# A change to a kernel

A Trainium2 kernel in raw Bass. Each change is traced through the code before it is run; then its result is given, and at the end why.

## The inputs

From the reference program:

~~~python
kernel_name = 'mk_rec_standalone_d1_rec_r8_06926e'
_drawn_inputs = setup_inputs
def setup_inputs(seed: int=0):
    np.random.seed(seed)
    _w = jnp.asarray
    def _rec_inputs():
        import jax
        import jax.numpy as jnp
        _rk = jax.random.key(seed)
        r_inputs = -0.000292821 + 1.00034 * jax.random.normal(jax.random.fold_in(_rk, 1), (1024, 32, 64), jnp.float32)
        return r_inputs
    r_inputs = _rec_inputs()
    def _L0_rec_setup():
        import jax, jax.numpy as jnp
        import numpy as np
        B, F_SIZE, DIM = (256, 32, 64)
        LAYER_SIZES = (128, 128)
        def _cin_forward(inputs, Ws, bs):
            batch, _, dim = inputs.shape
            x0 = inputs
            h = inputs
            finals = []
            n_layers = len(Ws)
            for i in range(n_layers):
                H = h.shape[1]
                M = x0.shape[1]
                z = jnp.einsum('bhd,bmd->bhmd', h, x0).reshape(batch, H * M, dim)
                out = jnp.einsum('bcd,oc->bod', z, Ws[i]) + bs[i][None, :, None]
                out = jax.nn.relu(out)
                size = Ws[i].shape[0]
                if i != n_layers - 1:
                    h = out[:, :size // 2, :]
                    finals.append(out[:, size // 2:, :])
                else:
                    finals.append(out)
            result = jnp.concatenate(finals, axis=1)
            return jnp.sum(result, axis=-1)
        key = jax.random.key(seed)
        k1, k2, k3 = jax.random.split(key, 3)
        inputs = jax.random.normal(k1, (B, F_SIZE, DIM), dtype=jnp.float32)
        W0 = jax.random.normal(k2, (128, F_SIZE * F_SIZE), dtype=jnp.float32) * 0.03
        b0 = jnp.zeros((128,), dtype=jnp.float32)
        W1 = jax.random.normal(k3, (128, 64 * F_SIZE), dtype=jnp.float32) * 0.03
        b1 = jnp.zeros((128,), dtype=jnp.float32)
        return {'inputs': inputs, 'W0': W0, 'b0': b0, 'W1': W1, 'b1': b1}
    _L0_rec_all = _L0_rec_setup()
    _L0_rec_in = {k: v for k, v in _L0_rec_all.items() if k in ('W0', 'b0', 'W1', 'b1')}
    del _L0_rec_all
    return {'r_inputs': r_inputs, 'L0_rec_W0': _L0_rec_in['W0'], 'L0_rec_b0': _L0_rec_in['b0'], 'L0_rec_W1': _L0_rec_in['W1'], 'L0_rec_b1': _L0_rec_in['b1']}
def setup_inputs(seed=0):
    import zlib
    import numpy as np
    out = dict(_drawn_inputs(seed))
    spreads = {'L0_rec_b0': (0.0, 0.1), 'L0_rec_b1': (0.0, 0.1)}
    factors = {}
    for name, (base, spread) in spreads.items():
        noise = np.random.default_rng([zlib.crc32(name.encode()), seed]).standard_normal(out[name].shape)
        drawn = base * np.exp(spread * noise) if base else spread * noise
        out[name] = jnp.asarray(drawn.astype(out[name].dtype))
    for name, factor in factors.items():
        out[name] = (out[name] * factor).astype(out[name].dtype)
    return out
~~~

## The kernel

This version passes the check below.

~~~python
from contextlib import ExitStack
import concourse.bass as bass
from concourse import mybir
F32 = mybir.dt.float32
F32R = mybir.dt.float32r
ALU = mybir.AluOpType
ACT = mybir.ActivationFunctionType
AX_X = mybir.AxisListType.X
P = 128
N = 512
H = 64
DIM = 64
BPC = N // DIM
BODY = 4
LEAD = 3
RING = 4
GPC = 5
SLABS = (4, 4, 4, 4, 3)
BY_POOL = (3, 3, 3, 3, 1)
BY_DVE = (0, 0, 0, 0, 1)
SPLIT = tuple(p + d for p, d in zip(BY_POOL, BY_DVE))
assert SPLIT[0:4] == (3, 3, 3, 3)
PAIRS = 40
COPY1, COPY2, COPY3 = [(0, 0, 40)], [(40, 0, 24), (104, 24, 16)], [(64, 0, 40)]
def past(count, n):
    return not isinstance(count, int) or count >= n
def build(nc, fields, spread, w0, w0swap, w1, takes, b0, b1, outT):
    S = fields.shape[1]
    CHUNKS = S // N
    BATCH = S // DIM
    assert CHUNKS % BODY == 0 and (BODY * GPC) % RING == 0
    with ExitStack() as ctx:
        def sb(name, shape, dt=F32):
            return ctx.enter_context(nc.sbuf_tensor(name, shape, dt))
        def ps(name, shape):
            return ctx.enter_context(nc.psum_tensor(name, shape, F32))
        def sem(name):
            return ctx.enter_context(nc.semaphore(name))
        qv = sb("qv", [P, BODY, 5, N])
        au = sb("au", [P, 2, 2, N])
        z = sb("z", [P, RING, 4, N])
        zh = sb("zh", [P, RING, 4, N], F32R)
        zl = sb("zl", [P, RING, 4, N], F32R)
        pair_h = sb("pair_h", [P, 2, N], F32R)
        pair_l = sb("pair_l", [P, N], F32R)
        staged_w1 = z[:, RING - 2].rearrange("p s n -> p (s n)").rearrange("p (s o) -> p s o", o=P)
        staged = z[:, RING - 1].rearrange("p s n -> p (s n)").rearrange("p (s o) -> p s o", o=P)
        staged_w0, staged_w0swap = staged[:, 0:5], staged[:, 5:10]
        w0f = sb("w0f", [P, 5, P])
        w0h = sb("w0h", [P, 5, P], F32R)
        w0l = sb("w0l", [P, 5, P], F32R)
        wuv_low = sb("wuv_low", [P, P])
        wuv = sb("wuv", [P, P], F32R)
        w1f = sb("w1f", [P, 4, P])
        w1h = sb("w1h", [P, 16, P], F32R)
        w1l = sb("w1l", [P, 16, P], F32R)
        takes_sb = sb("takes_sb", [P, 2])
        b0_sb = sb("b0_sb", [P, 1])
        b1_sb = sb("b1_sb", [P, 1])
        h = sb("h", [H, 2, N])
        p_sb = sb("p_sb", [P, 2, 4, N])
        r1 = sb("r1", [P, N])
        sum0 = sb("sum0", [P, BATCH + BODY * BPC])
        sum1 = sb("sum1", [P, BATCH])
        p_ps = ps("p_ps", [P, 4, N])
        au_ps = ps("au_ps", [P, 2, N])
        out0 = ps("out0", [P, N])
        out1 = ps("out1", [P, N])
        w0_loaded = sem("w0_loaded")
        w1_loaded = sem("w1_loaded")
        qv_loaded = [sem(f"qv_loaded{s}") for s in range(BODY)]
        au_loaded = [sem(f"au_loaded{s}") for s in range(BODY)]
        w0f_ready = sem("w0f_ready")
        w0h_ready = sem("w0h_ready")
        w0l_ready = sem("w0l_ready")
        w1h_ready = sem("w1h_ready")
        w1l_ready = sem("w1l_ready")
        au_ready = sem("au_ready")
        z_ready = sem("z_ready")
        zh_ready = sem("zh_ready")
        zl_pool_ready = sem("zl_pool_ready")
        zl_dve_ready = sem("zl_dve_ready")
        pair_ready = sem("pair_ready")
        pair_h_ready = sem("pair_h_ready")
        pair_l_ready = sem("pair_l_ready")
        group_done = sem("group_done")
        layer0_done = sem("layer0_done")
        h_ready = sem("h_ready")
        p_spread = [sem(f"p_spread{s}") for s in range(2)]
        p_ready = sem("p_ready")
        r1_ready = sem("r1_ready")
        sum0_ready = sem("sum0_ready")
        sum1_ready = sem("sum1_ready")
        stored = sem("stored")
        block = ctx.enter_context(nc.Block())
        def is_last(c, n=1):
            return isinstance(c, int) and c >= CHUNKS - n
        def leads(c):
            return LEAD + (min(c, CHUNKS - LEAD) if isinstance(c, int) else c)
        def group1(c, j):
            return 4 * c + leads(c) + j
        def slot1(c, k, j):
            return (group1(c, j) if isinstance(c, int) else k * GPC + LEAD + j) % RING
        def group0(c):
            return c if isinstance(c, int) and c < LEAD else c * GPC + 4 - 4 * LEAD
        def slot0(c, k):
            return (group0(c) if isinstance(c, int) else k * GPC + 4 - 4 * LEAD) % RING
        def among1(c, j, slabs):
            has = [n > 0 for n in slabs]
            return leads(c) * has[4] + c * sum(has[:4]) + sum(has[:j + 1])
        def among0(c, slabs):
            has = [n > 0 for n in slabs]
            return (c + 1) * has[4] + (0 if isinstance(c, int) and c < LEAD else (c + 1 - LEAD) * sum(has[:4]))
        def run(eng, chunk):
            for k in range(BODY):
                chunk(k, k)
            with eng.Fori(BODY, CHUNKS - BODY, BODY) as base:
                for k in range(BODY):
                    chunk(base + k, k)
            for k in range(BODY):
                chunk(CHUNKS - BODY + k, k)
        def next_(k, n=1):
            return (k + n) % BODY
        @block.sync
        def _(sp):
            def load(c, k):
                if past(c, 2):
                    sp.wait_ge(au_ready, c - 1)
                sp.dma_start(au[:, k % 2], spread[0:2, :, bass.ds(c * N, N)].rearrange("a p n -> p a n")).then_inc(au_loaded[k], 16)
                if past(c, BODY):
                    sp.wait_ge(z_ready, (c - BODY) * GPC + LEAD + 4)
                sp.dma_start(qv[:, k, 0:4], bass.AP(fields.tensor, c * N, [[0, 16], [4 * S, 8], [S, 4], [1, N]])).then_inc(qv_loaded[k], 16)
                sp.dma_start(qv[:, k, 4], spread[2, :, bass.ds(c * N, N)]).then_inc(qv_loaded[k], 16)
            def spread_h(c, k):
                sp.wait_ge(h_ready, c + 1)
                for i in range(4):
                    sp.dma_start(p_sb[:, k % 2, i], h[i:H:4, k % 2].unsqueeze(1).to_broadcast([H // 4, 8, N])).then_inc(p_spread[k % 2], 16)
            def chunk(c, k):
                load(c, k)
                if past(c, 1):
                    spread_h(c - 1, next_(k, -1))
            sp.dma_start(staged_w0, w0).then_inc(w0_loaded, 16)
            sp.dma_start(staged_w0swap, w0swap).then_inc(w0_loaded, 16)
            run(sp, chunk)
            spread_h(CHUNKS - 1, BODY - 1)
            sp.wait_ge(sum0_ready, CHUNKS)
            sp.wait_ge(sum1_ready, CHUNKS)
            sp.dma_start(outT[0:64, :], sum0[H:P, 0:BATCH]).then_inc(stored, 16)
            sp.dma_start(outT[64:192, :], sum1[:, :]).then_inc(stored, 16)
            sp.wait_ge(stored, 32)
        @block.scalar
        def _(act):
            act.dma_start(takes_sb[:], takes).then_inc(w0_loaded, 16)
            act.dma_start(b0_sb[:], b0).then_inc(w0_loaded, 16)
            def fetch(c, k):
                act.wait_ge(au_loaded[k], 16 * (c // BODY + 1))
                if past(c, 1):
                    act.wait_ge(pair_l_ready, 2 * c)
                nc.scalar.activation(au_ps[:], au[:, k % 2], ACT.Copy).then_inc(au_ready, 1)
            def high(j, group, slot):
                if SPLIT[j]:
                    act.wait_ge(z_ready, group + 1)
                    nc.scalar.activation(zh[:, slot, 0:SPLIT[j]], z[:, slot, 0:SPLIT[j]], ACT.Copy).then_inc(zh_ready, 1)
            def high_pair(c):
                act.wait_ge(pair_ready, c + 1)
                if past(c, 1):
                    act.wait_ge(layer0_done, c)
                nc.scalar.activation(pair_h[:], au_ps[:], ACT.Copy).then_inc(pair_h_ready, 1)
            def relu_h(c, k):
                act.wait_ge(layer0_done, c + 1)
                nc.scalar.activation(h[:, k % 2], out0[0:H], ACT.Relu, bias=b0_sb[0:H]).then_inc(h_ready, 1)
            def fetch_p(c, k):
                act.wait_ge(p_spread[k % 2], 4 * 16 * (c // 2 + 1))
                if past(c, 1):
                    act.wait_ge(z_ready, group1(c - 1, 3) + 1)
                nc.scalar.activation(p_ps[:], p_sb[:, k % 2], ACT.Copy).then_inc(p_ready, 1)
            def sums0(c):
                for b in range(BPC):
                    row = out0[H:P, b * DIM:(b + 1) * DIM]
                    last = nc.scalar.activation(row, row, ACT.Relu, bias=b0_sb[H:P],
                                                accum_out=sum0[H:P, bass.ds(c * BPC + b, 1)])
                last.then_inc(sum0_ready, 1)
            def relu1(c):
                act.wait_ge(group_done, group1(c, 3) + 1)
                if past(c, 1):
                    act.wait_ge(sum1_ready, c)
                nc.scalar.activation(r1[:], out1[:], ACT.Relu, bias=b1_sb[:]).then_inc(r1_ready, 1)
            fetch(0, 0)
            act.wait_ge(w0f_ready, 1)
            nc.scalar.activation(w0h[:], w0f[:], ACT.Copy).then_inc(w0h_ready, 1)
            high(4, group0(0), slot0(0, 0))
            high_pair(0)
            act.wait_ge(w1_loaded, 3 * 16)
            nc.scalar.activation(w1h[:], staged_w1, ACT.Copy).then_inc(w1h_ready, 1)
            fetch(1, 1)
            high(4, group0(1), slot0(1, 1))
            relu_h(0, 0)
            sums0(0)
            high_pair(1)
            fetch_p(0, 0)
            fetch(2, 2)
            high(4, group0(2), slot0(2, 2))
            relu_h(1, 1)
            sums0(1)
            high_pair(2)
            def chunk(c, k):
                high(0, group1(c, 0), slot1(c, k, 0))
                if past(c, 1):
                    relu1(c - 1)
                high(1, group1(c, 1), slot1(c, k, 1))
                if not is_last(c, 2):
                    relu_h(c + 2, next_(k, 2))
                high(2, group1(c, 2), slot1(c, k, 2))
                if not is_last(c, LEAD):
                    fetch(c + LEAD, next_(k, LEAD))
                if not is_last(c, 2):
                    sums0(c + 2)
                if not is_last(c):
                    fetch_p(c + 1, next_(k))
                high(3, group1(c, 3), slot1(c, k, 3))
                if not is_last(c, LEAD):
                    high(4, group0(c + LEAD), slot0(c + LEAD, next_(k, LEAD)))
                    high_pair(c + LEAD)
            run(act, chunk)
            relu1(CHUNKS - 1)
        @block.gpsimd
        def _(pool):
            for dst, src in ((staged_w1, w1), (b1_sb[:], b1), (w1f[:], w1.rearrange("p (j i) o -> p j i o", i=4)[:, :, 3])):
                pool.dma_start(dst, src).then_inc(w1_loaded, 16)
            def low(j, highs, slot):
                if BY_POOL[j]:
                    pool.wait_ge(zh_ready, highs)
                    nc.gpsimd.tensor_tensor(zl[:, slot, 0:BY_POOL[j]], z[:, slot, 0:BY_POOL[j]],
                                            zh[:, slot, 0:BY_POOL[j]].bitcast(F32), ALU.subtract).then_inc(zl_pool_ready, 1)
            low(4, among0(0, SPLIT), slot0(0, 0))
            low(4, among0(1, SPLIT), slot0(1, 1))
            low(4, among0(2, SPLIT), slot0(2, 2))
            def chunk(c, k):
                for j in range(4):
                    low(j, among1(c, j, SPLIT), slot1(c, k, j))
                if not is_last(c, LEAD):
                    low(4, among0(c + LEAD, SPLIT), slot0(c + LEAD, next_(k, LEAD)))
            run(pool, chunk)
        @block.vector
        def _(dve):
            def products0(c, k):
                slot = slot0(c, k)
                dve.wait_ge(qv_loaded[k], 2 * 16 * (c // BODY + 1))
                dve.wait_ge(au_ready, c + 1)
                if past(c, LEAD):
                    dve.wait_ge(group_done, group0(c) - RING + 1)
                nc.vector.tensor_tensor(z[:, slot, 0:3], au_ps[:, 0].unsqueeze(1).to_broadcast([P, 3, N]), qv[:, k, 0:3], ALU.mult).then_inc(z_ready, 1)
            def products_pair(c, k):
                dve.wait_ge(z_ready, group0(c) + 1)
                nc.vector.tensor_tensor(au_ps[:], au_ps[:], qv[:, k, 3:5], ALU.mult).then_inc(pair_ready, 1)
            def products1(c, k, j):
                slot = slot1(c, k, j)
                if j == 0:
                    dve.wait_ge(p_ready, c + 1)
                if past(group1(c, j), RING):
                    dve.wait_ge(group_done, group1(c, j) - RING + 1)
                nc.vector.tensor_tensor(z[:, slot], p_ps[:], qv[:, k, j].unsqueeze(1).to_broadcast([P, 4, N]), ALU.mult).then_inc(z_ready, 1)
            def low(j, highs, slot):
                if BY_DVE[j]:
                    dve.wait_ge(zh_ready, highs)
                    some = slice(BY_POOL[j], SPLIT[j])
                    nc.vector.tensor_tensor(zl[:, slot, some], z[:, slot, some], zh[:, slot, some].bitcast(F32), ALU.subtract).then_inc(zl_dve_ready, 1)
            def low_pair(c):
                dve.wait_ge(pair_h_ready, c + 1)
                nc.vector.tensor_tensor(pair_h[64:64 + PAIRS, 1], au_ps[64:64 + PAIRS, 1], pair_h[64:64 + PAIRS, 1].bitcast(F32), ALU.subtract).then_inc(pair_l_ready, 1)
                nc.vector.tensor_tensor(pair_l[:], au_ps[:, 0], pair_h[:, 0].bitcast(F32), ALU.subtract).then_inc(pair_l_ready, 1)
            def sums1(c):
                dve.wait_ge(r1_ready, c + 1)
                nc.vector.tensor_reduce(sum1[:, bass.ds(c * BPC, BPC)], r1[:].rearrange("p (b d) -> p b d", d=DIM), AX_X, ALU.add).then_inc(sum1_ready, 1)
            dve.wait_ge(w0_loaded, 4 * 16)
            nc.vector.tensor_tensor(w0f[:], staged_w0, staged_w0swap, ALU.add).then_inc(w0f_ready, 1)
            products0(0, 0)
            products_pair(0, 0)
            dve.wait_ge(w0h_ready, 1)
            nc.vector.tensor_tensor(w0l[:], w0f[:], w0h[:].bitcast(F32), ALU.subtract).then_inc(w0l_ready, 1)
            dve.wait_ge(w0l_ready, 1)
            nc.vector.tensor_scalar(wuv_low[:], w0l[:, 4].bitcast(F32), takes_sb[:, 1:2], None, ALU.mult).then_inc(w0l_ready, 1)
            dve.wait_ge(w0l_ready, 2)
            nc.vector.scalar_tensor_tensor(wuv[:], w0h[:, 4].bitcast(F32), takes_sb[:, 0:1], wuv_low[:], ALU.mult, ALU.add).then_inc(w0l_ready, 1)
            low(4, among0(0, SPLIT), slot0(0, 0))
            low_pair(0)
            products0(1, 1)
            products_pair(1, 1)
            low(4, among0(1, SPLIT), slot0(1, 1))
            low_pair(1)
            dve.wait_ge(w1h_ready, 1)
            nc.vector.tensor_tensor(w1l[:], staged_w1, w1h[:].bitcast(F32), ALU.subtract).then_inc(w1l_ready, 1)
            dve.wait_ge(w1l_ready, 1)
            products0(2, 2)
            products_pair(2, 2)
            def chunk(c, k):
                products1(c, k, 0)
                if not is_last(c, 2):
                    low(4, among0(c + 2, SPLIT), slot0(c + 2, next_(k, 2)))
                    low_pair(c + 2)
                products1(c, k, 1)
                low(0, among1(c, 0, SPLIT), slot1(c, k, 0))
                products1(c, k, 2)
                low(1, among1(c, 1, SPLIT), slot1(c, k, 1))
                products1(c, k, 3)
                low(2, among1(c, 2, SPLIT), slot1(c, k, 2))
                if past(c, 1):
                    sums1(c - 1)
                if not is_last(c, LEAD):
                    products0(c + LEAD, next_(k, LEAD))
                    products_pair(c + LEAD, next_(k, LEAD))
                low(3, among1(c, 3, SPLIT), slot1(c, k, 3))
            run(dve, chunk)
            sums1(CHUNKS - 1)
        @block.tensor
        def _(pe):
            def contract(out, slot, j, among, opens, closes, wf, wh, wl):
                if SPLIT[j]:
                    pe.wait_ge(zh_ready, among(SPLIT))
                for n in range(SPLIT[j]):
                    nc.tensor.matmul(out, wh(n), zh[:, slot, n], start=opens and n == 0, stop=False)
                    last = nc.tensor.matmul(out, wl(n), zh[:, slot, n], start=False, stop=False)
                for n in range(SPLIT[j], SLABS[j]):
                    last = nc.tensor.matmul(out, wf(n), z[:, slot, n], start=opens and n == 0, stop=closes and n == 3 and not SPLIT[j])
                if BY_DVE[j]:
                    pe.wait_ge(zl_dve_ready, among(BY_DVE))
                if BY_POOL[j]:
                    pe.wait_ge(zl_pool_ready, among(BY_POOL))
                for n in range(SPLIT[j]):
                    last = nc.tensor.matmul(out, wh(n), zl[:, slot, n], start=False, stop=closes and n == SPLIT[j] - 1)
                last.then_inc(group_done, 1)
            def contract0(c, k):
                if past(c, 1):
                    pe.wait_ge(h_ready, c)
                    pe.wait_ge(sum0_ready, c)
                pe.wait_ge(z_ready, group0(c) + 1)
                contract(out0[:], slot0(c, k), 4, lambda slabs: among0(c, slabs), True, False,
                         lambda n: w0f[:, n], lambda n: w0h[:, n], lambda n: w0l[:, n])
                pe.wait_ge(pair_h_ready, c + 1)
                nc.tensor.matmul(out0[:], w0h[:, 3], pair_h[:, 0], start=False, stop=False)
                nc.tensor.matmul(out0[:], w0l[:, 3], pair_h[:, 0], start=False, stop=False)
                pe.wait_ge(pair_l_ready, 2 * (c + 1))
                nc.tensor.matmul(out0[:], w0h[:, 3], pair_l[:], start=False, stop=False)
                nc.tensor.matmul(out0[:], wuv[:], pair_h[:, 1], start=False, stop=True).then_inc(layer0_done, 1)
            def contract1(c, k, j):
                if j == 0 and past(c, 1):
                    pe.wait_ge(r1_ready, c)
                pe.wait_ge(z_ready, group1(c, j) + 1)
                contract(out1[:], slot1(c, k, j), j, lambda slabs: among1(c, j, slabs), j == 0, j == 3,
                         lambda n: w1f[:, j], lambda n: w1h[:, 4 * j + n], lambda n: w1l[:, 4 * j + n])
            pe.wait_ge(w0h_ready, 1)
            pe.wait_ge(w0l_ready, 3)
            contract0(0, 0)
            contract0(1, 1)
            contract0(2, 2)
            pe.wait_ge(w1_loaded, 3 * 16)
            pe.wait_ge(w1h_ready, 1)
            pe.wait_ge(w1l_ready, 1)
            def chunk(c, k):
                contract1(c, k, 0)
                contract1(c, k, 1)
                contract1(c, k, 2)
                contract1(c, k, 3)
                if not is_last(c, LEAD):
                    contract0(c + LEAD, next_(k, LEAD))
            run(pe, chunk)
def kernel(r_inputs, L0_rec_W0, L0_rec_b0, L0_rec_W1, L0_rec_b1):
    import numpy as np
    import concourse.bacc as bacc
    from concourse.bass_utils import run_bass_kernel_spmd
    x = np.asarray(r_inputs)
    B, M, D = x.shape
    fields = np.ascontiguousarray(np.transpose(x, (1, 0, 2))).reshape(M, B * D)
    pairs = np.array([(4 * k + i, 4 * k + j) for k in range(4) for i in range(4) for j in range(i, 4)])
    s, i, mb = (t.reshape(-1) for t in np.meshgrid(np.arange(4), np.arange(4), np.arange(8), indexing="ij"))
    block = np.where(s < 3, (mb + s + 1) % 8, 4 + mb % 4)
    fa = (4 * block + i)[:, None]
    fq = 4 * mb[:, None] + np.arange(4)[None, :]
    w0t = np.concatenate([np.asarray(L0_rec_W0).T, np.zeros((1, 128), np.float32)], axis=0)
    uv = np.zeros((P, 2), int)
    rows = np.full((P, 5), 1024)
    swapped = np.full((P, 5), 1024)
    rows[:, 0:4] = fa * 32 + fq
    swapped[:, 0:4] = np.where(block[:, None] != mb[:, None], fq * 32 + fa, 1024)
    takes = np.zeros((P, 2), np.float32)
    for part, copy in ((0, COPY1), (1, COPY2), (0, COPY3)):
        for first, pair, n in copy:
            u, v = pairs[pair:pair + n, 0], pairs[pair:pair + n, 1]
            uv[first:first + n] = pairs[pair:pair + n]
            rows[first:first + n, 4] = u * 32 + v
            swapped[first:first + n, 4] = np.where(u != v, v * 32 + u, 1024)
            takes[first:first + n, part] = 1
    w1 = np.asarray(L0_rec_W1).reshape(128, 16, 4, 8, 4).transpose(1, 3, 4, 2, 0).reshape(128, 16, 128)
    spread = fields[np.stack([fa[:, 0], uv[:, 0], uv[:, 1]])]
    arrays = {"fields": fields, "spread": spread, "w0": w0t[rows], "w0swap": w0t[swapped], "w1": w1, "takes": takes,
              "b0": np.asarray(L0_rec_b0).reshape(128, 1), "b1": np.asarray(L0_rec_b1).reshape(128, 1)}
    arrays = {name: np.ascontiguousarray(a) for name, a in arrays.items()}
    nc = bacc.Bacc("TRN2", target_bir_lowering=False, num_devices=1)
    args = [nc.dram_tensor(name, a.shape, mybir.dt.from_np(a.dtype), kind="ExternalInput").ap() for name, a in arrays.items()]
    outT = nc.dram_tensor("outT", (192, B), F32, kind="ExternalOutput").ap()
    build(nc, *args, outT)
    res = run_bass_kernel_spmd(nc, [arrays], core_ids=[0])
    return np.ascontiguousarray(res.results[0]["outT"].T)
~~~

## The check

Each version is built for the chip and then run in the instruction-level simulator with its race detector on. The run must end, and the outputs must be finite and agree with the reference within bounds. A version can fail by a data race, a semaphore race, a deadlock, NaN or inf, wrong values, a read of memory that it has not written, or a refusal by the build. The simulator fills memory that was never written with NaN and refuses most reads of bytes that still belong to an earlier tile.

## Change 1, to the kernel above

~~~diff
--- before.py
+++ after.py
@@ -15,11 +15,9 @@
 LEAD = 3
 RING = 4
 GPC = 5
-SLABS = (4, 4, 4, 4, 3)
-BY_POOL = (3, 3, 3, 3, 1)
-BY_DVE = (0, 0, 0, 0, 1)
-SPLIT = tuple(p + d for p, d in zip(BY_POOL, BY_DVE))
-assert SPLIT[0:4] == (3, 3, 3, 3)
+SPLIT1 = 3
+SPLIT0 = 1
+assert LEAD < BODY and (BODY * GPC) % RING == 0
 PAIRS = 40
 COPY1, COPY2, COPY3 = [(0, 0, 40)], [(40, 0, 24), (104, 24, 16)], [(64, 0, 40)]
 def past(count, n):
@@ -28,7 +26,7 @@
     S = fields.shape[1]
     CHUNKS = S // N
     BATCH = S // DIM
-    assert CHUNKS % BODY == 0 and (BODY * GPC) % RING == 0
+    assert CHUNKS % BODY == 0
     with ExitStack() as ctx:
         def sb(name, shape, dt=F32):
             return ctx.enter_context(nc.sbuf_tensor(name, shape, dt))
@@ -39,11 +37,14 @@
         qv = sb("qv", [P, BODY, 5, N])
         au = sb("au", [P, 2, 2, N])
         z = sb("z", [P, RING, 4, N])
-        zh = sb("zh", [P, RING, 4, N], F32R)
-        zl = sb("zl", [P, RING, 4, N], F32R)
+        zh = sb("zh", [P, RING, SPLIT1, N], F32R)
+        zl = sb("zl", [P, RING, SPLIT1, N], F32R)
         pair_h = sb("pair_h", [P, 2, N], F32R)
         pair_l = sb("pair_l", [P, N], F32R)
-        staged_w1 = z[:, RING - 2].rearrange("p s n -> p (s n)").rearrange("p (s o) -> p s o", o=P)
+        h = sb("h", [H, N])
+        p_sb = sb("p_sb", [P, 2, 4, N])
+        r1 = sb("r1", [P, N])
+        staged_w1 = p_sb[:, 0].rearrange("p i n -> p (i n)").rearrange("p (s o) -> p s o", o=P)
         staged = z[:, RING - 1].rearrange("p s n -> p (s n)").rearrange("p (s o) -> p s o", o=P)
         staged_w0, staged_w0swap = staged[:, 0:5], staged[:, 5:10]
         w0f = sb("w0f", [P, 5, P])
@@ -57,9 +58,6 @@
         takes_sb = sb("takes_sb", [P, 2])
         b0_sb = sb("b0_sb", [P, 1])
         b1_sb = sb("b1_sb", [P, 1])
-        h = sb("h", [H, 2, N])
-        p_sb = sb("p_sb", [P, 2, 4, N])
-        r1 = sb("r1", [P, N])
         sum0 = sb("sum0", [P, BATCH + BODY * BPC])
         sum1 = sb("sum1", [P, BATCH])
         p_ps = ps("p_ps", [P, 4, N])
@@ -78,15 +76,15 @@
         au_ready = sem("au_ready")
         z_ready = sem("z_ready")
         zh_ready = sem("zh_ready")
-        zl_pool_ready = sem("zl_pool_ready")
-        zl_dve_ready = sem("zl_dve_ready")
+        zl1_ready = sem("zl1_ready")
+        zl0_ready = sem("zl0_ready")
         pair_ready = sem("pair_ready")
         pair_h_ready = sem("pair_h_ready")
         pair_l_ready = sem("pair_l_ready")
         group_done = sem("group_done")
         layer0_done = sem("layer0_done")
         h_ready = sem("h_ready")
-        p_spread = [sem(f"p_spread{s}") for s in range(2)]
+        p_spread = sem("p_spread")
         p_ready = sem("p_ready")
         r1_ready = sem("r1_ready")
         sum0_ready = sem("sum0_ready")
@@ -105,12 +103,6 @@
             return c if isinstance(c, int) and c < LEAD else c * GPC + 4 - 4 * LEAD
         def slot0(c, k):
             return (group0(c) if isinstance(c, int) else k * GPC + 4 - 4 * LEAD) % RING
-        def among1(c, j, slabs):
-            has = [n > 0 for n in slabs]
-            return leads(c) * has[4] + c * sum(has[:4]) + sum(has[:j + 1])
-        def among0(c, slabs):
-            has = [n > 0 for n in slabs]
-            return (c + 1) * has[4] + (0 if isinstance(c, int) and c < LEAD else (c + 1 - LEAD) * sum(has[:4]))
         def run(eng, chunk):
             for k in range(BODY):
                 chunk(k, k)
@@ -123,10 +115,11 @@
             return (k + n) % BODY
         @block.sync
         def _(sp):
-            def load(c, k):
+            def load_au(c, k):
                 if past(c, 2):
                     sp.wait_ge(au_ready, c - 1)
                 sp.dma_start(au[:, k % 2], spread[0:2, :, bass.ds(c * N, N)].rearrange("a p n -> p a n")).then_inc(au_loaded[k], 16)
+            def load_qv(c, k):
                 if past(c, BODY):
                     sp.wait_ge(z_ready, (c - BODY) * GPC + LEAD + 4)
                 sp.dma_start(qv[:, k, 0:4], bass.AP(fields.tensor, c * N, [[0, 16], [4 * S, 8], [S, 4], [1, N]])).then_inc(qv_loaded[k], 16)
@@ -134,14 +127,23 @@
             def spread_h(c, k):
                 sp.wait_ge(h_ready, c + 1)
                 for i in range(4):
-                    sp.dma_start(p_sb[:, k % 2, i], h[i:H:4, k % 2].unsqueeze(1).to_broadcast([H // 4, 8, N])).then_inc(p_spread[k % 2], 16)
-            def chunk(c, k):
-                load(c, k)
-                if past(c, 1):
-                    spread_h(c - 1, next_(k, -1))
+                    sp.dma_start(p_sb[:, k % 2, i], h[i:H:4].unsqueeze(1).to_broadcast([H // 4, 8, N])).then_inc(p_spread, 16)
+            def chunk(c, k):
+                if not is_last(c):
+                    load_au(c + 1, next_(k))
+                if not past(c, LEAD):
+                    load_qv(c, k)
+                if isinstance(c, int) and c == 2:
+                    sp.wait_ge(w1l_ready, 1)
+                if past(c, 2):
+                    spread_h(c - 2, next_(k, -2))
+                if past(c, LEAD):
+                    load_qv(c, k)
             sp.dma_start(staged_w0, w0).then_inc(w0_loaded, 16)
             sp.dma_start(staged_w0swap, w0swap).then_inc(w0_loaded, 16)
+            load_au(0, 0)
             run(sp, chunk)
+            spread_h(CHUNKS - 2, BODY - 2)
             spread_h(CHUNKS - 1, BODY - 1)
             sp.wait_ge(sum0_ready, CHUNKS)
             sp.wait_ge(sum1_ready, CHUNKS)
@@ -157,23 +159,28 @@
                 if past(c, 1):
                     act.wait_ge(pair_l_ready, 2 * c)
                 nc.scalar.activation(au_ps[:], au[:, k % 2], ACT.Copy).then_inc(au_ready, 1)
-            def high(j, group, slot):
-                if SPLIT[j]:
-                    act.wait_ge(z_ready, group + 1)
-                    nc.scalar.activation(zh[:, slot, 0:SPLIT[j]], z[:, slot, 0:SPLIT[j]], ACT.Copy).then_inc(zh_ready, 1)
+            def high(group, slot, split):
+                act.wait_ge(z_ready, group + 1)
+                nc.scalar.activation(zh[:, slot, 0:split], z[:, slot, 0:split], ACT.Copy).then_inc(zh_ready, 1)
+            def high1(c, k, i):
+                high(group1(c, i), slot1(c, k, i), SPLIT1)
+            def high0(c, k):
+                high(group0(c), slot0(c, k), SPLIT0)
             def high_pair(c):
                 act.wait_ge(pair_ready, c + 1)
                 if past(c, 1):
                     act.wait_ge(layer0_done, c)
                 nc.scalar.activation(pair_h[:], au_ps[:], ACT.Copy).then_inc(pair_h_ready, 1)
-            def relu_h(c, k):
+            def relu_h(c):
                 act.wait_ge(layer0_done, c + 1)
-                nc.scalar.activation(h[:, k % 2], out0[0:H], ACT.Relu, bias=b0_sb[0:H]).then_inc(h_ready, 1)
-            def fetch_p(c, k):
-                act.wait_ge(p_spread[k % 2], 4 * 16 * (c // 2 + 1))
-                if past(c, 1):
-                    act.wait_ge(z_ready, group1(c - 1, 3) + 1)
-                nc.scalar.activation(p_ps[:], p_sb[:, k % 2], ACT.Copy).then_inc(p_ready, 1)
+                nc.scalar.activation(h[:], out0[0:H], ACT.Relu, bias=b0_sb[0:H]).then_inc(h_ready, 1)
+            def fetch_p(c, k, half):
+                if half == 0:
+                    act.wait_ge(p_spread, 4 * 16 * (c + 1))
+                if past(c, 1):
+                    act.wait_ge(z_ready, group1(c - 1, 2 * half + 1) + 1)
+                some = slice(2 * half, 2 * half + 2)
+                nc.scalar.activation(p_ps[:, some], p_sb[:, k % 2, some], ACT.Copy).then_inc(p_ready, 1)
             def sums0(c):
                 for b in range(BPC):
                     row = out0[H:P, b * DIM:(b + 1) * DIM]
@@ -188,58 +195,53 @@
             fetch(0, 0)
             act.wait_ge(w0f_ready, 1)
             nc.scalar.activation(w0h[:], w0f[:], ACT.Copy).then_inc(w0h_ready, 1)
-            high(4, group0(0), slot0(0, 0))
+            high0(0, 0)
             high_pair(0)
             act.wait_ge(w1_loaded, 3 * 16)
             nc.scalar.activation(w1h[:], staged_w1, ACT.Copy).then_inc(w1h_ready, 1)
             fetch(1, 1)
-            high(4, group0(1), slot0(1, 1))
-            relu_h(0, 0)
+            high0(1, 1)
+            relu_h(0)
             sums0(0)
             high_pair(1)
-            fetch_p(0, 0)
             fetch(2, 2)
-            high(4, group0(2), slot0(2, 2))
-            relu_h(1, 1)
+            high0(2, 2)
+            fetch_p(0, 0, 0)
+            fetch_p(0, 0, 1)
+            relu_h(1)
             sums0(1)
             high_pair(2)
             def chunk(c, k):
-                high(0, group1(c, 0), slot1(c, k, 0))
-                if past(c, 1):
-                    relu1(c - 1)
-                high(1, group1(c, 1), slot1(c, k, 1))
-                if not is_last(c, 2):
-                    relu_h(c + 2, next_(k, 2))
-                high(2, group1(c, 2), slot1(c, k, 2))
+                high1(c, k, 0)
                 if not is_last(c, LEAD):
                     fetch(c + LEAD, next_(k, LEAD))
+                if past(c, 1):
+                    relu1(c - 1)
+                high1(c, k, 1)
+                if not is_last(c):
+                    fetch_p(c + 1, next_(k), 0)
+                if not is_last(c, 2):
+                    relu_h(c + 2)
+                high1(c, k, 2)
+                high1(c, k, 3)
                 if not is_last(c, 2):
                     sums0(c + 2)
+                if not is_last(c, LEAD):
+                    high0(c + LEAD, next_(k, LEAD))
+                    high_pair(c + LEAD)
                 if not is_last(c):
-                    fetch_p(c + 1, next_(k))
-                high(3, group1(c, 3), slot1(c, k, 3))
-                if not is_last(c, LEAD):
-                    high(4, group0(c + LEAD), slot0(c + LEAD, next_(k, LEAD)))
-                    high_pair(c + LEAD)
+                    fetch_p(c + 1, next_(k), 1)
             run(act, chunk)
             relu1(CHUNKS - 1)
         @block.gpsimd
         def _(pool):
-            for dst, src in ((staged_w1, w1), (b1_sb[:], b1), (w1f[:], w1.rearrange("p (j i) o -> p j i o", i=4)[:, :, 3])):
+            for dst, src in ((staged_w1, w1), (b1_sb[:], b1), (w1f[:], w1.rearrange("p (i j) o -> p i j o", i=4)[:, :, 3])):
                 pool.dma_start(dst, src).then_inc(w1_loaded, 16)
-            def low(j, highs, slot):
-                if BY_POOL[j]:
-                    pool.wait_ge(zh_ready, highs)
-                    nc.gpsimd.tensor_tensor(zl[:, slot, 0:BY_POOL[j]], z[:, slot, 0:BY_POOL[j]],
-                                            zh[:, slot, 0:BY_POOL[j]].bitcast(F32), ALU.subtract).then_inc(zl_pool_ready, 1)
-            low(4, among0(0, SPLIT), slot0(0, 0))
-            low(4, among0(1, SPLIT), slot0(1, 1))
-            low(4, among0(2, SPLIT), slot0(2, 2))
-            def chunk(c, k):
-                for j in range(4):
-                    low(j, among1(c, j, SPLIT), slot1(c, k, j))
-                if not is_last(c, LEAD):
-                    low(4, among0(c + LEAD, SPLIT), slot0(c + LEAD, next_(k, LEAD)))
+            def chunk(c, k):
+                for i in range(4):
+                    slot = slot1(c, k, i)
+                    pool.wait_ge(zh_ready, group1(c, i) + 1)
+                    nc.gpsimd.tensor_tensor(zl[:, slot], z[:, slot, 0:SPLIT1], zh[:, slot].bitcast(F32), ALU.subtract).then_inc(zl1_ready, 1)
             run(pool, chunk)
         @block.vector
         def _(dve):
@@ -253,18 +255,17 @@
             def products_pair(c, k):
                 dve.wait_ge(z_ready, group0(c) + 1)
                 nc.vector.tensor_tensor(au_ps[:], au_ps[:], qv[:, k, 3:5], ALU.mult).then_inc(pair_ready, 1)
-            def products1(c, k, j):
-                slot = slot1(c, k, j)
-                if j == 0:
-                    dve.wait_ge(p_ready, c + 1)
-                if past(group1(c, j), RING):
-                    dve.wait_ge(group_done, group1(c, j) - RING + 1)
-                nc.vector.tensor_tensor(z[:, slot], p_ps[:], qv[:, k, j].unsqueeze(1).to_broadcast([P, 4, N]), ALU.mult).then_inc(z_ready, 1)
-            def low(j, highs, slot):
-                if BY_DVE[j]:
-                    dve.wait_ge(zh_ready, highs)
-                    some = slice(BY_POOL[j], SPLIT[j])
-                    nc.vector.tensor_tensor(zl[:, slot, some], z[:, slot, some], zh[:, slot, some].bitcast(F32), ALU.subtract).then_inc(zl_dve_ready, 1)
+            def products1(c, k, i):
+                slot = slot1(c, k, i)
+                if i % 2 == 0:
+                    dve.wait_ge(p_ready, 2 * c + i // 2 + 1)
+                if past(group1(c, i), RING):
+                    dve.wait_ge(group_done, group1(c, i) - RING + 1)
+                nc.vector.tensor_tensor(z[:, slot], p_ps[:, i].unsqueeze(1).to_broadcast([P, 4, N]), qv[:, k, 0:4], ALU.mult).then_inc(z_ready, 1)
+            def low0(c, k):
+                slot = slot0(c, k)
+                dve.wait_ge(zh_ready, group0(c) + 1)
+                nc.vector.tensor_tensor(zl[:, slot, 0:SPLIT0], z[:, slot, 0:SPLIT0], zh[:, slot, 0:SPLIT0].bitcast(F32), ALU.subtract).then_inc(zl0_ready, 1)
             def low_pair(c):
                 dve.wait_ge(pair_h_ready, c + 1)
                 nc.vector.tensor_tensor(pair_h[64:64 + PAIRS, 1], au_ps[64:64 + PAIRS, 1], pair_h[64:64 + PAIRS, 1].bitcast(F32), ALU.subtract).then_inc(pair_l_ready, 1)
@@ -282,85 +283,77 @@
             nc.vector.tensor_scalar(wuv_low[:], w0l[:, 4].bitcast(F32), takes_sb[:, 1:2], None, ALU.mult).then_inc(w0l_ready, 1)
             dve.wait_ge(w0l_ready, 2)
             nc.vector.scalar_tensor_tensor(wuv[:], w0h[:, 4].bitcast(F32), takes_sb[:, 0:1], wuv_low[:], ALU.mult, ALU.add).then_inc(w0l_ready, 1)
-            low(4, among0(0, SPLIT), slot0(0, 0))
+            low0(0, 0)
             low_pair(0)
             products0(1, 1)
             products_pair(1, 1)
-            low(4, among0(1, SPLIT), slot0(1, 1))
+            low0(1, 1)
             low_pair(1)
+            products0(2, 2)
+            products_pair(2, 2)
             dve.wait_ge(w1h_ready, 1)
             nc.vector.tensor_tensor(w1l[:], staged_w1, w1h[:].bitcast(F32), ALU.subtract).then_inc(w1l_ready, 1)
-            dve.wait_ge(w1l_ready, 1)
-            products0(2, 2)
-            products_pair(2, 2)
             def chunk(c, k):
                 products1(c, k, 0)
                 if not is_last(c, 2):
-                    low(4, among0(c + 2, SPLIT), slot0(c + 2, next_(k, 2)))
+                    low0(c + 2, next_(k, 2))
                     low_pair(c + 2)
                 products1(c, k, 1)
-                low(0, among1(c, 0, SPLIT), slot1(c, k, 0))
                 products1(c, k, 2)
-                low(1, among1(c, 1, SPLIT), slot1(c, k, 1))
                 products1(c, k, 3)
-                low(2, among1(c, 2, SPLIT), slot1(c, k, 2))
                 if past(c, 1):
                     sums1(c - 1)
                 if not is_last(c, LEAD):
                     products0(c + LEAD, next_(k, LEAD))
                     products_pair(c + LEAD, next_(k, LEAD))
-                low(3, among1(c, 3, SPLIT), slot1(c, k, 3))
             run(dve, chunk)
             sums1(CHUNKS - 1)
         @block.tensor
         def _(pe):
-            def contract(out, slot, j, among, opens, closes, wf, wh, wl):
-                if SPLIT[j]:
-                    pe.wait_ge(zh_ready, among(SPLIT))
-                for n in range(SPLIT[j]):
-                    nc.tensor.matmul(out, wh(n), zh[:, slot, n], start=opens and n == 0, stop=False)
-                    last = nc.tensor.matmul(out, wl(n), zh[:, slot, n], start=False, stop=False)
-                for n in range(SPLIT[j], SLABS[j]):
-                    last = nc.tensor.matmul(out, wf(n), z[:, slot, n], start=opens and n == 0, stop=closes and n == 3 and not SPLIT[j])
-                if BY_DVE[j]:
-                    pe.wait_ge(zl_dve_ready, among(BY_DVE))
-                if BY_POOL[j]:
-                    pe.wait_ge(zl_pool_ready, among(BY_POOL))
-                for n in range(SPLIT[j]):
-                    last = nc.tensor.matmul(out, wh(n), zl[:, slot, n], start=False, stop=closes and n == SPLIT[j] - 1)
+            def contract1(c, k, i):
+                slot = slot1(c, k, i)
+                if i == 0 and past(c, 1):
+                    pe.wait_ge(r1_ready, c)
+                pe.wait_ge(zh_ready, group1(c, i) + 1)
+                for j in range(SPLIT1):
+                    nc.tensor.matmul(out1[:], w1h[:, 4 * i + j], zh[:, slot, j], start=i == 0 and j == 0, stop=False)
+                    nc.tensor.matmul(out1[:], w1l[:, 4 * i + j], zh[:, slot, j], start=False, stop=False)
+                nc.tensor.matmul(out1[:], w1f[:, i], z[:, slot, 3], start=False, stop=False)
+                pe.wait_ge(zl1_ready, 4 * c + i + 1)
+                for j in range(SPLIT1):
+                    last = nc.tensor.matmul(out1[:], w1h[:, 4 * i + j], zl[:, slot, j], start=False, stop=i == 3 and j == SPLIT1 - 1)
                 last.then_inc(group_done, 1)
             def contract0(c, k):
+                slot = slot0(c, k)
                 if past(c, 1):
                     pe.wait_ge(h_ready, c)
                     pe.wait_ge(sum0_ready, c)
-                pe.wait_ge(z_ready, group0(c) + 1)
-                contract(out0[:], slot0(c, k), 4, lambda slabs: among0(c, slabs), True, False,
-                         lambda n: w0f[:, n], lambda n: w0h[:, n], lambda n: w0l[:, n])
+                pe.wait_ge(zh_ready, group0(c) + 1)
+                for j in range(SPLIT0):
+                    nc.tensor.matmul(out0[:], w0h[:, j], zh[:, slot, j], start=j == 0, stop=False)
+                    nc.tensor.matmul(out0[:], w0l[:, j], zh[:, slot, j], start=False, stop=False)
+                for j in range(SPLIT0, 3):
+                    nc.tensor.matmul(out0[:], w0f[:, j], z[:, slot, j], start=False, stop=False)
                 pe.wait_ge(pair_h_ready, c + 1)
                 nc.tensor.matmul(out0[:], w0h[:, 3], pair_h[:, 0], start=False, stop=False)
                 nc.tensor.matmul(out0[:], w0l[:, 3], pair_h[:, 0], start=False, stop=False)
+                pe.wait_ge(zl0_ready, c + 1)
+                for j in range(SPLIT0):
+                    last = nc.tensor.matmul(out0[:], w0h[:, j], zl[:, slot, j], start=False, stop=False)
+                last.then_inc(group_done, 1)
                 pe.wait_ge(pair_l_ready, 2 * (c + 1))
                 nc.tensor.matmul(out0[:], w0h[:, 3], pair_l[:], start=False, stop=False)
                 nc.tensor.matmul(out0[:], wuv[:], pair_h[:, 1], start=False, stop=True).then_inc(layer0_done, 1)
-            def contract1(c, k, j):
-                if j == 0 and past(c, 1):
-                    pe.wait_ge(r1_ready, c)
-                pe.wait_ge(z_ready, group1(c, j) + 1)
-                contract(out1[:], slot1(c, k, j), j, lambda slabs: among1(c, j, slabs), j == 0, j == 3,
-                         lambda n: w1f[:, j], lambda n: w1h[:, 4 * j + n], lambda n: w1l[:, 4 * j + n])
             pe.wait_ge(w0h_ready, 1)
             pe.wait_ge(w0l_ready, 3)
-            contract0(0, 0)
-            contract0(1, 1)
-            contract0(2, 2)
+            for c in range(LEAD):
+                contract0(c, c)
             pe.wait_ge(w1_loaded, 3 * 16)
             pe.wait_ge(w1h_ready, 1)
             pe.wait_ge(w1l_ready, 1)
             def chunk(c, k):
-                contract1(c, k, 0)
-                contract1(c, k, 1)
-                contract1(c, k, 2)
-                contract1(c, k, 3)
+                for i in range(4):
+                    contract1(c, k, i)
                 if not is_last(c, LEAD):
                     contract0(c + LEAD, next_(k, LEAD))
             run(pe, chunk)
@@ -390,7 +383,7 @@
             rows[first:first + n, 4] = u * 32 + v
             swapped[first:first + n, 4] = np.where(u != v, v * 32 + u, 1024)
             takes[first:first + n, part] = 1
-    w1 = np.asarray(L0_rec_W1).reshape(128, 16, 4, 8, 4).transpose(1, 3, 4, 2, 0).reshape(128, 16, 128)
+    w1 = np.asarray(L0_rec_W1).reshape(128, 16, 4, 8, 4).transpose(1, 3, 2, 4, 0).reshape(128, 16, 128)
     spread = fields[np.stack([fa[:, 0], uv[:, 0], uv[:, 1]])]
     arrays = {"fields": fields, "spread": spread, "w0": w0t[rows], "w0swap": w0t[swapped], "w1": w1, "takes": takes,
               "b0": np.asarray(L0_rec_b0).reshape(128, 1), "b1": np.asarray(L0_rec_b1).reshape(128, 1)}
~~~

### Trace

**Step 1, the diff in order.**
- Constants: `SLABS`/`BY_*`/`SPLIT` become `SPLIT1 = 3`, `SPLIT0 = 1`. Layer 0 now splits one slab, and the other two are fp32.
- `zh`, `zl` shrink to 3 slabs, `h` loses its double buffer, and `staged_w1` moves from `z` slot 2 to `p_sb[:, 0]`.
- Semaphores: `zl1_ready`, `zl0_ready`, and one `p_spread` in place of two.
- `among*` is removed; the `zh_ready` counts become group numbers.
- sync: `load_au` runs one chunk ahead, `spread_h` lags two, and a `w1l_ready` wait appears at c == 2.
- scalar: `fetch_p` is halved and the chunk order changes.
- gpsimd: only layer-1 lows; the `w1f` source is regrouped.
- vector: `products1` runs over i; `low0`; one `w1l_ready` wait is gone.
- tensor: `contract` is inlined, the `z_ready` waits go, and zl0 comes later.
- Host: the `w1` transpose changes.

**Step 2, weights against products.** `products1` now writes slab j of group i as `p_ps[:, i]` times `qv[:, k, 0:4]`. The host transpose gives axes (a, mb, i, j, o), so slab 4*i + j pairs row 4a+i with field 4mb+j. `h[i:H:4]` repeated 8 times puts row 4a+i on partition 8a+mb, and the fields pattern puts field 4mb+j there. `w1f` takes j = 3 for each i, and PE uses `w1f[:, i]` with `z[:, slot, 3]`. The index algebra agrees. Layer 0 covers j = 0 by the split and 1, 2 by fp32, with slab 3 in the pair; `start=j == 0` occurs once.

**Step 3, group counts.** DVE writes products0 for 0, 1, 2, then per chunk `products1(c,0..3)` and `products0(c+3)`: groups 5c+3..5c+6, then 5c+7. Act issues its highs in exactly that order, so `zh_ready` = group+1. PE's `group_done` follows the same order. Pool increments `zl1_ready` four times a chunk (4c+i+1); DVE increments `zl0_ready` once per c. At c = 125..127 no layer-0 group is added, and `leads` caps at 128, which matches. Slots: 5k+3+j mod 4 equals the integer form since c ≡ k mod 4.

**Step 4, the dropped `z_ready` waits on PE.** Does PE read z slab 3 before it is written? It waits `zh_ready` group+1, and that copy itself waited `z_ready` group+1, which fires when the whole four-slab product completes. The chain covers every slab.

**Step 5, reuse of z, zh, zl.** Group g overwrites group g-4. DVE waits `group_done` g-3, and that increment sits on the last zl matmul, after every z and zh read of that group (PE matmuls complete in order, as the Trainium skill's TensorE page states). Pool's read of z and zh is covered, since PE waited `zl1_ready`. Act, Pool and DVE writes into zh/zl follow `z_ready` for g. Group 3 goes to slot 3 without a `group_done` wait. The staged w0 there was read by the `w0f` add, and DVE later waits `w0h_ready`, which follows `w0f_ready`. Slot 2 no longer holds w1, so the removed DVE wait protected nothing that remains.

**Step 6, staged w1 in `p_sb[:, 0]`.** 4×512 floats equal 16×128. The first overwriter is `spread_h(0)` in sync's chunk 2, behind `sp.wait_ge(w1l_ready, 1)`. That subtraction waited `w1h_ready`, so both readers are finished. `spread_h(1)` writes the other half. The order holds.

**Step 7, one h buffer and one `p_spread`.** Can `relu_h(c+2)` overwrite h under the DMAs of `spread_h(c+1)`? In chunk c, `fetch_p(c+1, ., 0)` precedes it on Act and waits `p_spread` 64(c+2), the full total of those four DMAs; in the prologue `fetch_p(0,0,0)` precedes `relu_h(1)`. The same order keeps `spread_h(c+2)` from incrementing before that wait is met, because it needs `h_ready` c+3. So the count cannot be filled by a later transfer, the hazard which the Trainium skill's DMA page describes. p_sb parity: `spread_h(c)` follows `relu_h(c)` in Act chunk c-2, after `fetch_p(c-2, ., 1)` at the end of chunk c-3, and Act is a strict FIFO.

**Step 8, halves of `p_ps`.** Each slab is one 2 KiB bank. Half 0 of chunk c+1 writes banks 0, 1 after `z_ready` for `group1(c,1)`; half 1 writes banks 2, 3 after `group1(c,3)`. DVE waits `p_ready` 2c+1 at i = 0 and 2c+2 at i = 2. Act may write bank 0 while DVE reads bank 2: different banks, allowed by the PSUM page. The half-1 copy reads data for which half 0 already waited.

**Step 9, au and qv.** `load_au(c+1)` waits `au_ready` c, so `fetch(c-1)` has released that half; c+1 = 2 waits 1. Sync's `au_loaded` reuse four chunks later waits `au_ready` c+3. `load_qv(c)` waits 5(c-4)+7 = `group1(c-4,3)`+1, the last reader. `fetch(c+3)`, now earlier, still waits `pair_l_ready` 2(c+3), when `low_pair(c+2)` has left `au_ps`; `low_pair(c+2)` itself waited `pair_h_ready` from `high_pair(c+2)`.

**Step 10, deadlock, prologue.** Sync: au0, au1, qv0; then au2 after fetch(0), qv1; then au3 after fetch(1), qv2; then `w1l_ready`, `h_ready` 1. DVE reaches w1l after `products_pair(2)`, which needs fetch(2) and qv2 only. Act reaches fetch(2) after `relu_h(0)` and `high_pair(1)`, which need `contract0(0)`. Only afterwards does Act wait in `fetch_p(0)`. `relu_h(1)` needs `contract0(1)` with `pair_l_ready` 4, already supplied. No cycle appears.

**Step 11, deadlock, chunk c.** `fetch(c+3)` needs `low_pair(c+2)`, behind `products1(c,0)`: `p_ready` 2c+1 comes from chunk c-1 and group 5c-1 is `group1(c-1,1)`. `relu1(c-1)` needs `contract1(c-1,3)`, whose highs are in chunk c-1. `fetch_p(c+1,0)` needs `spread_h(c+1)`: sync chunk c+3 first waits `au_ready` c+3, from `fetch(c+2)` in chunk c-1, and `h_ready` c+2 is from chunk c-1. `relu_h(c+2)` needs `contract0(c+2)`, which needs `low0` and `low_pair(c+2)`. `high1(c,2)` needs `fetch_p(c,1)` from chunk c-1; `high1(c,3)` needs group 5c+2 = `group0(c+2)`. `high0(c+3)` needs qv c+3 after `spread_h(c+1)`, `au_ready` c+4 from this chunk, and group 5c+3, released by `contract1(c,0)` after `relu1(c-1)`. Every edge points backwards.

**Step 12, tail.** Chunk 125 issues `fetch_p(126)`, `relu_h(127)`; sync ends with `spread_h(126, 2)`, `spread_h(127, 3)`, matching parity. `h_ready` 127 comes from chunk 124. `load_au` stops at 127. `low0(127)` in chunk 125 uses `high0(127)` from chunk 124.

**Step 13, banks and operands.** PSUM still totals 4+2+1+1 banks. out0 is guarded by `h_ready` and `sum0_ready`, out1 by `r1_ready`. Each DVE operation has one PSUM input; Pool touches SBUF only. SBUF shrinks.

**Step 14, weighing.** No fault was found. The riskiest new access is the single h buffer together with the single `p_spread` count; `act.wait_ge(p_spread, 4 * 16 * (c + 1))`, placed before the next `relu_h`, closes both. The staged w1 overwrite is closed by the sync wait. The forecast is a pass.

Verdict before the run: it passes the check (chance of passing: 91 in 100).

### Result

The version passed the check.

## Why change 1 passed

A near version failed with a data race:

~~~text
RaceCondition: Single-core race (core 0)
WRITE(h) without proper synchronization with prior op READ(h) that updates p_spread to 80, but this WRITE only waited on p_spread >= 64. The prior op is SDMA packets on HWDGE queue of SP (qSPDynamicHW) engines 0,1,2,3,4,5,6,7,8,9,10,11,12,13,14,15 (#17 on engine 0).
Prior Instruction I-75 :  SP DMACopy wait:S[h_ready]>=2 out=[dt.float32@p_sb_set:[[2048, 128], [1, 1], [1, 512]]] in=[dt.float32@h_set:[[2048, 16], [0, 8], [1, 512]]] queue=qSPDynamicHW mode=Copy oob_is_err=True cce_op=AluOpType.bypass single_packet=False ant_dge_precooked=False  update:S[p_spread]+=16
[cut]
~~~

From that version to this one (the hunks that bear on the fault; 10 others are left out):

~~~diff
--- before.py
+++ after.py
@@ -175,5 +175,5 @@
                 act.wait_ge(layer0_done, c + 1)
                 nc.scalar.activation(h[:], out0[0:H], ACT.Relu, bias=b0_sb[0:H]).then_inc(h_ready, 1)
-            def fetch_p(c, half):
+            def fetch_p(c, k, half):
                 if half == 0:
                     act.wait_ge(p_spread, 4 * 16 * (c + 1))
@@ -220,16 +219,17 @@
                     relu1(c - 1)
                 high1(c, k, 1)
+                if not is_last(c):
+                    fetch_p(c + 1, next_(k), 0)
+                if not is_last(c, 2):
+                    relu_h(c + 2)
+                high1(c, k, 2)
+                high1(c, k, 3)
                 if not is_last(c, 2):
                     sums0(c + 2)
-                high1(c, k, 2)
-                if not is_last(c, 2):
-                    relu_h(c + 2)
-                high1(c, k, 3)
-                if not is_last(c):
-                    fetch_p(c + 1, 0)
-                    fetch_p(c + 1, 1)
                 if not is_last(c, LEAD):
                     high0(c + LEAD, next_(k, LEAD))
                     high_pair(c + LEAD)
+                if not is_last(c):
+                    fetch_p(c + 1, next_(k), 1)
             run(act, chunk)
             relu1(CHUNKS - 1)
~~~

The easiest break is the single `h` tile. `relu_h(c + 2)` overwrites it while the four DMAs of `spread_h(c + 1)` may still be reading. In this version `fetch_p(c + 1, next_(k), 0)` stands before `relu_h(c + 2)` on Act, and its `act.wait_ge(p_spread, 4 * 16 * (c + 1))`, for chunk c + 1, asks for 64(c + 2): all four transfers of that spread. `spread_h(c + 2)` cannot add to the count early, since it waits for `h_ready` c + 3, which that same `relu_h` raises.

The near version put `relu_h(c + 2)` before both halves of `fetch_p(c + 1, ...)`. At its first trip `relu_h(2)` therefore had only the wait of `fetch_p(0, 0)`, 64. The message shows this: I-75 waits `h_ready` >= 2, so it belongs to `spread_h(1)`; it is that spread's first DMA, raising `p_spread` to 80, while the write to `h` waited only for 64. The writer's name is not printed, but count and tile point to `relu_h(2)`. This version waits for 128 there.

The deciding rule is the message's: an engine's write over bytes that DMAs read must be ordered after every earlier one of those reads, here by a wait for the count that covers them. The Trainium skill's DMA page agrees that only the full increments show a transfer finished. In the kernel before the change, `h` had two halves chosen by `k % 2`.

The trace in hindsight. Step 7 decided it: it asked exactly the near version's question and closed it with the `p_spread` total of 64(c + 2). The group, qv and tail counts recount correctly. Step 3's slot equality is stated too widely: at c = 126 and 127, where `leads` is capped, 5k+3+j mod 4 differs from the integer form. This does no harm, since `slot1` uses the k form only inside the loop, for c = 4 to 123.

Step 13 is false in "Each DVE operation has one PSUM input": `low0`, `sums1` and the weight preparation have none, so the true figure is at most one, which still keeps the rule.

The simulator's pass settles, for its own model, the doubts over the staged w1 overwrite, the halves of `p_ps` and deadlock. A chip was not run. No step rested on left-out lines.

To carry over. When a double-buffered tile read by DMAs becomes a single buffer, check that the overwriting engine has already waited for the full semaphore total of the latest DMAs reading it, not the total of the set before.
